# A change to a kernel

A Trainium2 kernel in Tile for eight cores. Each change is traced through the code before it is run; then its result is given, and at the end why.

## The inputs

From the reference program:

~~~python
kernel_name = 'mk_macaron_d1_jaxref_r4_5c4b86'
~~~

The reference program's inputs, by name, type and shape, before any split over the cores:

~~~text
L0_attn_x: bfloat16 [2, 2048, 256]
L0_attn_W_dq: bfloat16 [256, 64]
L0_attn_W_uq: bfloat16 [64, 256]
L0_attn_W_dkv: bfloat16 [256, 64]
L0_attn_W_uk: bfloat16 [64, 256]
L0_attn_W_uv: bfloat16 [64, 256]
L0_attn_W_o: bfloat16 [256, 256]
L0_ffn_wqkv: bfloat16 [2, 256, 1536]
L0_ffn_q_scale: bfloat16 [2, 64]
L0_ffn_k_scale: bfloat16 [2, 64]
L0_ffn_wo: bfloat16 [2, 512, 256]
L0_ffn_ln_g: bfloat16 [2, 256]
L0_ffn_ln_b: bfloat16 [2, 256]
L0_ffn_w1: bfloat16 [2, 256, 1364]
L0_ffn_b1: bfloat16 [2, 1364]
L0_ffn_w2: bfloat16 [2, 682, 256]
L0_ffn_b2: bfloat16 [2, 256]
~~~

## The kernel

This version passes the check below. Parts that the changes do not touch are left out, as marked.

~~~python
import ml_dtypes
import numpy as np
import concourse.bass as bass
from concourse import mybir
A = mybir.ActivationFunctionType
O = mybir.AluOpType
X = mybir.AxisListType.X
F16 = mybir.dt.float16
F32 = mybir.dt.float32
BF = mybir.dt.bfloat16
GROUP = [list(range(8))]
T = 512
HALO = 128
# ... lines 14 to 22 left out
def _tables():
# ... lines 24 to 26 left out
    pos = np.arange(-HALO, T, dtype=np.float64)
    ang = pos[None] * inv[:, None]
    sc = base[:, None] ** ((pos[None] - 192) / 64)
    cq, sq = 8.0 * np.cos(ang) * sc, 8.0 * np.sin(ang) * sc
    ck, sk = np.cos(ang) / sc, np.sin(ang) / sc
    rep = lambda t: np.tile(t, (4, 1))
    rope = np.stack([rep(cq), rep(sq), rep(ck), rep(sk)], 1).astype(np.float32)
    eye = np.eye(128)
    kk, qq = np.arange(128)[:, None], np.arange(128)[None]
    tri = np.where(kk <= qq, 0.0, NEG)
# ... lines 37 to 39 left out
    mats = np.concatenate([m.astype(np.float64) for m in (eye, eye - 1 / 256, -np.ones((128, 128)) / 256, np.ones((128, 128)) / 256, blk, -eye / MSC, tri.T, tri, kbias)], 1)
    return rope.astype(np.float16), mats.astype(ml_dtypes.bfloat16)
class Net:
    def __init__(self, tc, ins, outs, P, PS):
        self.tc, self.nc, self.ins, self.outs, self.P, self.PS = tc, tc.nc, ins, outs, P, PS
    def big(self, dt=F32, shape=None):
        return self.PS.tile(shape or [128, 2, 512], dt, name="big", tag="big", bufs=self.nbig)
    def one(self, dt=F32, shape=None):
        return self.PS.tile(shape or [128, 512], dt, name="one", tag="one", bufs=self.none)
    def tmp(self, shape, dt, tag, bufs=2):
        return self.P.tile(shape, dt, name=tag, tag=tag, bufs=bufs)
    def keep(self, shape, dt, name):
        return self.P.tile(shape, dt, name=name, tag=name, bufs=1)
    def after(self, inst, prev, why):
        self.tc.add_manual_dep(inst.ins, prev.ins.name, mybir.DependencyInfo(mybir.DependencyClass.NoSync, mybir.DependencyReason.DATA), reason=why)
    def setup(self):
        nc, ins, keep = self.nc, self.ins, self.keep
        rope, mats = _tables()
        nc.scalar.preload_act_table_set("natural_log_exp_and_others")
        xin = keep([128, 4, 256], BF, "xin")
        nc.sync.dma_start(out=xin[:], in_=ins["L0_attn_x"].rearrange("a (t p) d -> p (a t) d", p=128))
        self.xin = xin
        matb = keep([128, 1025], BF, "matb")
# ... lines 63 to 65 left out
        self.eyeb, self.cen, self.mcen, self.var1, self.blk, self.meye = [mat(i) for i in range(6)]
        self.triq, self.trik = mat(6), mat(7)
        self.tri2 = matb[:, None, 768:1024].rearrange("p a (b c) -> p a b c", b=2).to_broadcast([128, 2, 2, 128])
        self.raw, self.wqkv, self.wqk = [], [], []
        wsrc = [ins["L0_ffn_wqkv"][l].rearrange("(k p) f -> p k f", p=128) for l in range(2)]
        self.raw = [self.tmp([128, 2, 1024], BF, "raw", 2) for l in range(2)]
        self.wqkv = [keep([128, 2, 512], BF, f"wv{l}") for l in range(2)]
        nc.sync.dma_start(out=self.raw[0][:], in_=wsrc[0][:, :, 0:1024])
        rows = keep([48, 128], BF, "rows")
        nc.gpsimd.memset(rows[:], 0.0)
        for n, r in (("L0_ffn_q_scale", 0), ("L0_ffn_k_scale", 4)):
            nc.gpsimd.dma_start(out=rows[r:r + 4, :].rearrange("r (j d) -> r j d", j=4), in_=ins[n].rearrange("l (h d) -> (l h) d", h=2)[:, None, :].to_broadcast([4, 4, 32]))
        for n, r in (("L0_ffn_ln_g", 8), ("L0_ffn_ln_b", 12), ("L0_ffn_b2", 16)):
            nc.gpsimd.dma_start(out=rows[r:r + 4, :], in_=ins[n].rearrange("l (k p) -> (l k) p", p=128))
        b1d = ins["L0_ffn_b1"]
        for l in range(2):
            for g in range(2):
                nc.gpsimd.dma_start(out=rows[20 + 11 * l + 5 * g:25 + 11 * l + 5 * g, :], in_=b1d[l, 682 * g:682 * g + 640].rearrange("(c p) -> c p", p=128))
            nc.gpsimd.dma_start(out=rows[30 + 11 * l:31 + 11 * l, :].rearrange("r (g f) -> r g f", g=2)[:, :, 0:42], in_=b1d[l:l + 1, :].rearrange("l (g f) -> l g f", g=2)[:, :, 640:682])
        ropef = keep([128, 4, HALO + T], F16, "ropef")
        rope_d = nc.inline_tensor(rope)
        nc.scalar.dma_start(out=ropef[:], in_=rope_d[:, :, :])
        self.ropef = ropef
        cst = keep([128, 4], F32, "cst")
        flag_d = nc.inline_tensor(np.tile(np.array([0, 1, 1, 1, 0, 1, 1, 1], np.float32)[:, None], (1, 128)))
        pid = nc.scalar.partition_id()
        nc.scalar.dma_start(out=cst[:, 3:4], in_=flag_d[bass.ds(pid, 1), :].rearrange("a p -> p a"))
        nc.vector.memset(cst[:, 1:2], 1e-5)
        nc.vector.memset(cst[:, 2:3], 1e-30)
        self.kbias, self.eps, self.tiny, self.flag = cst[:, 0:1], cst[:, 1:2], cst[:, 2:3], cst[:, 3:4]
        nc.scalar.dma_start(out=self.wqkv[0][:], in_=wsrc[0][:, :, 1024:1536])
# ... lines 97 to 103 stand in the diff
        eye16 = keep([128, 128], F16, "eye16")
        nc.vector.tensor_copy(eye16[:], self.eyeb)
        self.eye16 = eye16[:]
        nc.vector.tensor_copy(cst[:, 0:1], matb[:, 1024:1025])
        self.x16 = keep([128, 2, 1 + HALO + T], F16, "x16")
# ... lines 109 to 116 stand in the diff
        self.hT = keep([128, 6, T], F16, "hT")
        nc.gpsimd.memset(self.hT[:, 5, :], 0.0)
        self.load_x()
        self.cols = keep([128, 48], F32, "cols")
        self.colb = keep([128, 48], BF, "colb")
        tp = self.one(BF, [128, 48])
        nc.tensor.transpose(tp[:], rows[:], self.eyeb[0:48, 0:48])
        nc.vector.tensor_copy(self.cols[:], tp[:])
        nc.vector.tensor_copy(self.colb[:], tp[:])
        self.b2 = lambda l, k: self.cols[:, 16 + 2 * l + k:17 + 2 * l + k]
        self.prep_qk(0)
    def prep_qk(self, l):
        nc, keep = self.nc, self.keep
        wp = keep([128, 2, 2, 2, 2, 128], BF, f"wqk{l}")
# ... lines 131 to 145 stand in the diff
        eng.dma_start(out=self.w1b[l][:], in_=ins["L0_ffn_w1"][l].rearrange("(k p) f -> p k f", p=128))
        eng.dma_start(out=self.wo[l][:], in_=ins["L0_ffn_wo"][l].rearrange("(k p) f -> p k f", p=128))
        nc.gpsimd.memset(self.w2[l][:, 5, :], 0.0)
        eng.dma_start(out=self.w2[l][:, 0:5, :], in_=ins["L0_ffn_w2"][l, 0:640].rearrange("(k p) f -> p k f", p=128))
        eng.dma_start(out=self.w2[l][0:42, 5, :], in_=ins["L0_ffn_w2"][l, 640:682])
    def prep_ff(self, l):
        nc, keep, w1b = self.nc, self.keep, self.w1b[l]
        w1 = keep([128, 2, 11, 128], F16, f"w1s{l}")
        w1p = keep([128, 2, 128], BF, f"w1p{l}")
        nc.gpsimd.memset(w1p[:], 0.0)
        for g in range(2):
            nc.gpsimd.tensor_copy(w1p[:, :, 64 * g:64 * g + 42], w1b[:, :, 682 * g + 640:682 * g + 682])
        for k in range(2):
            lg = self.cols[:, 8 + 2 * l + k:9 + 2 * l + k]
            nc.vector.tensor_scalar(w1[:, k, 0:10, :].rearrange("p (g c) f -> p g (c f)", g=2), w1b[:, k, :].rearrange("p (g f) -> p g f", g=2)[:, :, 0:640], lg, None, op0=O.mult)
            nc.vector.tensor_scalar(w1[:, k, 10, :], w1p[:, k, :], lg, None, op0=O.mult)
        pb = self.one()
        for c in range(11):
            for k in range(2):
                if c < 10:
                    o = 128 * c if c < 5 else 682 + 128 * (c - 5)
                    lh = w1b[:, k, o:o + 128]
                else:
                    lh = w1p[:, k, :]
                nc.tensor.matmul(pb[:, c:c + 1], lh, self.colb[:, 12 + 2 * l + k:13 + 2 * l + k], start=(k == 0), stop=(k == 1))
        b1 = keep([128, 11], F32, f"b1{l}")
        nc.vector.tensor_tensor(b1[:], pb[:, 0:11], self.cols[:, 20 + 11 * l:31 + 11 * l], op=O.add)
        self.w1[l], self.b1[l] = w1, b1
    def load_mla(self):
        nc, ins, keep = self.nc, self.ins, self.keep
        wd = keep([128, 2, 128], BF, "wd")
        nc.sync.dma_start(out=wd[:, :, 0:64], in_=ins["L0_attn_W_dq"].rearrange("(k p) f -> p k f", p=128))
        nc.sync.dma_start(out=wd[:, :, 64:128], in_=ins["L0_attn_W_dkv"].rearrange("(k p) f -> p k f", p=128))
        wu = keep([128, 2, 64], BF, "wu")
        wuv = keep([128, 2, 32], BF, "wuv")
        nc.gpsimd.memset(wu[:], 0.0)
        nc.gpsimd.memset(wuv[:], 0.0)
        for h in range(2):
            nc.sync.dma_start(out=wu[0:64, h, 32 * h:32 * h + 16], in_=ins["L0_attn_W_uq"][:, 16 * h:16 * h + 16])
        nc.sync.dma_start(out=wu[64:128, 0, :].rearrange("p (h d) -> p h d", h=2)[:, :, 0:16], in_=ins["L0_attn_W_uk"].rearrange("p (h d) -> p h d", h=2))
        nc.sync.dma_start(out=wuv[64:128, :, 0:16], in_=ins["L0_attn_W_uv"].rearrange("p (h d) -> p h d", h=2))
        nc.gpsimd.tensor_scalar(wu[0:64], wu[0:64], 0.25, None, op0=O.mult)
        woA = keep([128, 2, 256], BF, "woA")
        nc.sync.dma_start(out=woA[:], in_=ins["L0_attn_W_o"].rearrange("(k p) f -> p k f", p=128))
# ... lines 190 to 213 stand in the diff
        nc.gpsimd.tensor_copy(send[:], self.x16[:, :, T:T + 129])
        ev = self.tmp([128, 8, 2, 129], F16, "hev", 1)
        with tc.collective(replica_groups=GROUP, shared_outs=[ev[:]], sems=1) as cc:
            (recv,) = cc.sems
            cc.remote_dma_broadcast_einops(ev[:], send[:], remote_sem=recv, repeat="R p k f -> S p R k f")
            cc.wait_inc(recv, 16, acquire=[ev[:]])
        slot = (nc.vector.partition_id() + 7) % 8
        nc.vector.tensor_scalar(self.x16[:, :, 0:129], ev[:, bass.ds(slot, 1), :, :].rearrange("p a k f -> p (a k) f"), self.flag, None, op0=O.mult)
    def col_exchange(self):
        nc, tc = self.nc, self.tc
        send = self.tmp([128, 2], F16, "csend")
        nc.vector.tensor_copy(send[:, 0:1], self.xm16[:, 1, T:T + 1])
        nc.vector.tensor_copy(send[:, 1:2], self.xm16[:, 1, T:T + 1])
        ev = self.tmp([128, 8, 2], F16, "cev")
        with tc.collective(replica_groups=GROUP, shared_outs=[ev[:]], sems=1) as cc:
            (recv,) = cc.sems
            cc.remote_dma_broadcast_einops(ev[:], send[:], remote_sem=recv, repeat="R p f -> S p R f")
# ... lines 231 to 239 stand in the diff
        for h in range(2):
            nc.tensor.matmul(ss[:], self.blk, sq[:, h, :], start=(h == 0), stop=(h == 1))
        rn = self.tmp([128, w], F32, "rs")
# ... lines 243 to 327 stand in the diff
        for k in range(2):
            nc.tensor.matmul(ps[:], self.xcols(k, 128 * (t - 1), 128), self.wqkv[l][:, k, :], start=(k == 0), stop=(k == 1))
        nc.scalar.activation(self.vA[:, t, :, 0:64], ps[:].rearrange("p (h d) -> p h d", h=8), A.Copy)
    def attend(self, i0):
# ... lines 332 to 353 stand in the diff
            for h in range(8):
                pr = probs[h // 2]
                ov = o[:, h // 4, 65 * (h % 4):65 * (h % 4) + 65]
                for kt in range(2):
                    nc.tensor.matmul(ov, pr[:, 2 * (h % 2) + qi, kt, :], self.vA[:, i0 + qi + kt, h, :], start=(kt == 0), stop=(kt == 1))
            rl = self.tmp([128, 2, 4], F32, "rl")
            og = o[:, :, 0:260].rearrange("p b (h d) -> p b h d", h=4)
            nc.vector.reciprocal(rl[:], og[:, :, :, 64])
            ot = self.tmp([128, 2, 4, 64], F16, "o16")
            nc.vector.tensor_tensor(ot[:], og[:, :, :, 0:64], rl[:, :, :, None].to_broadcast([128, 2, 4, 64]), op=O.mult)
            tp = self.one(F16, [128, 4, 128])
            for k in range(4):
                nc.tensor.transpose(tp[:, k, :], ot[:].rearrange("p b h d -> p (b h d)")[:, 128 * k:128 * k + 128], self.eye16)
            i = i0 + qi
            nc.vector.tensor_copy(self.oT[:, :, 128 * i:128 * i + 128], tp[:])
    def own16(self):
# ... lines 370 to 391 stand in the diff
        c16 = self.keep([128, T], F16, "c16")
        nc.scalar.activation(c16[:], cp[:], A.Copy)
        call = self.tmp([128, 8, T], F16, "wide", 1)
        with tc.collective(replica_groups=GROUP, shared_outs=[call[:]], sems=1) as cc:
            (recv,) = cc.sems
            cc.remote_dma_broadcast_einops(call[:], c16[:], remote_sem=recv, repeat="R p f -> S p R f")
            cc.wait_inc(recv, 16, acquire=[call[:]])
        self.QT = QT = [self.tmp([128, 2048], F16, "QT0", 1), self.tmp([128, 2048], F16, "oT", 1)]
        self.KT = KT = self.keep([128, 2048], F16, "KT")
        self.VT = VT = self.keep([128, 2, 16, 64], BF, "VT")
        wuv = self.wuv[:].rearrange("p h d -> p (h d)")
        for qb in range(4):
            sl = slice(512 * qb, 512 * qb + 512)
            qs = self.big()
            ks = self.one()
            for b in range(2):
                nc.tensor.matmul(ks[64 * b:64 * b + 64, :], self.wu[64:128, 0, :], call[64:128, 4 * b + qb, :], start=True, stop=True)
                for h in range(2):
                    nc.tensor.matmul(qs[64 * b:64 * b + 64, h, :], self.wu[0:64, h, :], call[0:64, 4 * b + qb, :], start=True, stop=True)
            nc.scalar.activation(KT[:, sl], ks[:], A.Identity, bias=self.kbias)
            nc.vector.tensor_copy(QT[0][:, sl], qs[:, 0, :])
            nc.scalar.activation(QT[1][:, sl], qs[:, 1, :], A.Copy)
        for b in range(2):
            for hf in range(2):
                pv = self.one()
                for kt in range(8):
                    nc.tensor.matmul(pv[:, 64 * kt:64 * kt + 64], call[64:128, 4 * b + 2 * hf + kt // 4, 128 * (kt % 4):128 * (kt % 4) + 128], wuv[64:128, :], start=True, stop=True)
                nc.vector.tensor_copy(VT[:, b, 8 * hf:8 * hf + 8, :], pv[:].rearrange("p (t d) -> p t d", t=8))
        nc.gpsimd.memset(VT[:].rearrange("p b t (h d) -> p (b t h) d", h=2)[:, :, 16:17], 1.0)
        self.mp = [self.keep([128, 2, 4, 32], BF, f"mp{i}") for i in range(4)]
        for t in self.mp:
# ... lines 423 to 431 stand in the diff
                    for f in lst[len(lst) * i // n:len(lst) * (i + 1) // n]:
                        f()
        orecv = self.keep([128, 4, 256], F16, "orecv")
        od = self.keep([128, 8, 4, 32], F16, "od")
        with tc.collective(replica_groups=GROUP, shared_outs=[od[:]], sems=1) as cc:
            (recv,) = cc.sems
# ... lines 438 to 444 stand in the diff
                nc.tensor.transpose(tp[:, 128 * t:128 * t + 128], orecv[:, t, 128 * k:128 * k + 128], self.eye16)
            nc.scalar.activation(oT[:, k, :], tp[:], A.Copy)
        ps = self.big()
        for m in range(2):
# ... lines 449 to 461 stand in the diff
                for j in range(2):
                    r = slice(64 * j, 64 * j + 64)
                    nc.tensor.matmul(s[:, j, 0:w], QT[g2][r, 128 * i:128 * i + 128], KT[r, 512 * kb:512 * kb + w], start=True, stop=True, skip_group_check=True)
                if kb == nkb - 1:
                    for j in range(2):
                        nc.tensor.matmul(s[:, j, w - 128:w], self.eyeb, self.triq, start=False, stop=True, skip_group_check=True)
                nc.vector.tensor_reduce(mx[:, 2 * g2:2 * g2 + 2, kb:kb + 1], s[:, :, 0:w], axis=X, op=O.max)
            def fold(nkb=nkb, mx=mx, mp=mp):
                for h in range(2):
                    nc.vector.tensor_reduce(mp[:, h, h::2, 16:17], mx[:, 2 * h:2 * h + 2, 0:nkb], axis=X, op=O.max)
            steps += [lambda kb=kb, g2=g2, f=scores: f(kb, g2) for kb in range(nkb) for g2 in range(2)]
            steps.append(fold)
        def augment():
            q = slice(256 * qb, 256 * qb + 256)
            for h in range(2):
# ... lines 477 to 483 stand in the diff
    def mla_out(self, qb):
        nc, QT, KT, VT = self.nc, self.QT, self.KT, self.VT
# ... lines 486 to 504 stand in the diff
                state["ov"] = self.PS.tile([128, 256], F32, name="acc", tag="acc", bufs=1)
            ov = state["ov"]
            pr = state[m, g2]
            for kk in range(2):
                kt = 2 * m + kk
                lo = 0 if m < last or kk == 0 else 128
                for j in range(2):
                    g = 2 * j + g2
                    nc.tensor.matmul(ov[32 * g:32 * g + 32, lo:256], VT[:, j, kt, 32 * g2:32 * g2 + 32], pr[:, j, 256 * kk:256 * kk + 256 - lo], start=(kt == 0), stop=True, skip_group_check=True)
        def finish():
            of = self.tmp([128, 256], F32, "of", 1)
            nc.scalar.activation(of[:], state["ov"][:], A.Copy)
            tp = self.one(shape=[128, 2, 4, 32])
            for t in range(2):
                nc.tensor.transpose(tp[:, t, :, :].rearrange("p g d -> p (g d)"), of[:, 128 * t:128 * t + 128], self.eye32)
            rl = self.tmp([128, 2, 4], F32, "rl2")
            nc.vector.reciprocal(rl[:], tp[:, :, :, 16])
            qb2, t0 = qb // 2, 2 * (qb % 2)
            for b in range(2):
                dst = self.osend[:, 4 * b + qb2, t0:t0 + 2, :].rearrange("p t (h d) -> p t h d", h=2)
                nc.vector.tensor_tensor(dst, tp[:, :, 2 * b:2 * b + 2, 0:16], rl[:, :, 2 * b:2 * b + 2, None].to_broadcast([128, 2, 2, 16]), op=O.mult)
        units = [(m, g2) for m in range(last + 1) for g2 in range(2)]
# ... lines 527 to 533 left out
        steps.append(finish)
        return steps
    def finish(self):
        nc, tc = self.nc, self.tc
        z = self.tmp([128, 2, T], BF, "zb")
        nc.scalar.activation(z[:], self.x32[:], A.Copy)
        zt = self.keep([128, 4, 256], BF, "zt")
        for t in range(4):
            tp = self.one(BF, [128, 256])
            for k in range(2):
                nc.tensor.transpose(tp[:, 128 * k:128 * k + 128], z[:, k, 128 * t:128 * t + 128], self.eyeb)
            nc.vector.tensor_copy(zt[:, t, :], tp[:])
        every = self.tmp([128, 8, 4, 256], BF, "wide", 1)
        with tc.collective(replica_groups=GROUP, shared_outs=[every[:]], sems=1) as cc:
            (recv,) = cc.sems
            cc.remote_dma_broadcast_einops(every[:], zt[:], remote_sem=recv, repeat="R p t f -> S p R t f")
            cc.wait_inc(recv, 16, acquire=[every[:]])
        nc.sync.dma_start(out=self.outs[0].rearrange("a (s t p) d -> p (a s) t d", p=128, t=4), in_=every[:])
    def load_x(self):
        nc = self.nc
        tp = self.big(BF, [128, 2, 512])
        for t in range(4):
            for k in range(2):
                nc.tensor.transpose(tp[:, k, 128 * t:128 * t + 128], self.xin[:, t, 128 * k:128 * k + 128], self.eyeb)
        nc.vector.tensor_copy(self.x32[:], tp[:])
def kernel(tc, ins, outs):
    with tc.sbuf_pool(name="sb", bufs=1) as P:
        n = Net(tc, ins, outs, P, None)
        def stage(name, nbig, none, *fs):
            with tc.psum_pool(name=name, bufs=1) as PS:
# ... lines 564 to 569 stand in the diff
~~~

## The check

Each version is built for the chip and then run in the instruction-level simulator with its race detector on. The run must end, and the outputs must be finite and agree with the reference within bounds. A version can fail by a data race, a semaphore race, a deadlock, NaN or inf, wrong values, a read of memory that it has not written, or a refusal by the build. The simulator fills memory that was never written with NaN and refuses most reads of bytes that still belong to an earlier tile. Tile gives a tile its slot at its first write; tiles of one tag take their slots in the order in which the code first writes them, while other ready work may be reordered; a deadlock over slots is found when the kernel is built. The race detector takes semaphore waits and drains, with what follows from them, as order. Queue order serves between TensorE's matmuls and transposes, except in the row-tile case below; on another engine it does not order a compute instruction's write after an earlier compute instruction's read, whatever the distance. It also counts as data races, when nothing orders them, two engines on one PSUM bank and 32-partition quadrant, reads included; two matmuls from different row tiles of one tiling mode into one bank and quadrant; and two Pool instructions in which different Q7 cores both read or both write the same 16 partitions, the cores being counted from each operand's start partition. A wait on an engine's compute instruction covers its earlier compute instructions. Most reads of SBUF or PSUM bytes last written under another tensor's name are refused, padding included.

## Change 1, to the kernel above

~~~diff
--- before.py
+++ after.py
@@ -97,7 +97,7 @@
         self.wo = [keep([128, 4, 256], BF, f"wo{l}") for l in range(2)]
         self.w2 = [keep([128, 6, 256], BF, f"w2{l}") for l in range(2)]
         self.w1, self.b1, self.w1b = [None, None], [None, None], [None, None]
-        self.wqk, self.tq, self.tk = [None, None], [None, None], [None, None]
+        self.wqk, self.tab, self.tah = [None, None], [None, None], [None, None]
         self.load_ff(0, nc.sync)
         nc.sync.dma_start(out=self.raw[1][:], in_=wsrc[1][:, :, 0:1024])
         nc.scalar.dma_start(out=self.wqkv[1][:], in_=wsrc[1][:, :, 1024:1536])
@@ -109,8 +109,7 @@
         self.xm16 = keep([128, 2, 1 + T], F16, "xm16")
         self.r32 = keep([128, 2, T], F32, "r32")
         self.x32 = keep([128, 2, T], F32, "x32")
-        self.qT = [keep([128, 2, T], F16, f"qT{p}") for p in range(2)]
-        self.kT = [keep([128, 2, HALO + T], F16, f"kT{p}") for p in range(2)]
+        self.QK = [keep([128, 2, 2, HALO + T], F16, f"QK{p}") for p in range(2)]
         self.vA = keep([128, 5, 8, 65], F16, "vA")
         nc.vector.memset(self.vA[:, 1:5, :, 64:65], 1.0)
         nc.vector.tensor_copy(self.vA[:, 0, :, 64:65], self.flag[:, None, :].to_broadcast([128, 8, 1]))
@@ -131,15 +130,16 @@
         for two in range(2):
             nc.vector.tensor_copy(wp[:].rearrange("p k w q t (h d) -> p (k w q) t h d", h=4)[:, :, two, :, :],
                                   self.raw[l][:].rearrange("p k (w h t d) -> p (k w) h t d", w=4, h=4, t=2)[:, :, :, two, :])
-        tq = keep([128, 2, 2, T], F16, f"tq{l}")
-        tk = keep([128, 2, 2, HALO + T], F16, f"tk{l}")
+        eng = nc.vector if l == 0 else nc.gpsimd
+        tab = keep([128, 2, 2, 2, T], F16, f"tab{l}")
+        tah = keep([128, 2, 2, HALO], F16, f"tah{l}")
         for t in range(2):
             for h in range(2):
-                nc.vector.tensor_scalar(tk[:, t, h, :], self.ropef[:, 2 + t, :], self.cols[:, 4 + 2 * l + h:5 + 2 * l + h], None, op0=O.mult)
-        for t in range(2):
-            for h in range(2):
-                nc.vector.tensor_scalar(tq[:, t, h, :], self.ropef[:, t, HALO:], self.cols[:, 2 * l + h:2 * l + h + 1], None, op0=O.mult)
-        self.wqk[l], self.tq[l], self.tk[l] = wp, tq, tk
+                cq, ck = self.cols[:, 2 * l + h:2 * l + h + 1], self.cols[:, 4 + 2 * l + h:5 + 2 * l + h]
+                eng.tensor_scalar(tab[:, t, h, 0, :], self.ropef[:, t, HALO:], cq, None, op0=O.mult)
+                eng.tensor_scalar(tab[:, t, h, 1, :], self.ropef[:, 2 + t, HALO:], ck, None, op0=O.mult)
+                eng.tensor_scalar(tah[:, t, h, :], self.ropef[:, 2 + t, 0:HALO], ck, None, op0=O.mult)
+        self.wqk[l], self.tab[l], self.tah[l] = wp, tab, tah
     def load_ff(self, l, eng):
         nc, ins = self.nc, self.ins
         self.w1b[l] = self.tmp([128, 2, 1364], BF, "w1b", 1)
@@ -190,24 +190,25 @@
         eye32 = keep([128, 128], F32, "eye32")
         nc.gpsimd.tensor_copy(eye32[:], self.eyeb)
         self.wd, self.wu, self.wuv, self.woA, self.eye32 = wd, wu, wuv, woA, eye32[:]
-    def norm(self, src):
-        nc = self.nc
-        xc = self.big()
+    def norm(self, src, w):
+        nc = self.nc
+        xc = self.big() if w == T else self.one(shape=[128, 2, w])
         for k in range(2):
             nc.tensor.matmul(xc[:, k, :], self.cen, src(k), start=True, stop=False)
             nc.tensor.matmul(xc[:, k, :], self.mcen, src(1 - k), start=False, stop=True)
-        sq = self.tmp([128, 2, T], BF, "sq")
+        sq = self.tmp([128, 2, w], BF, "sq")
         nc.scalar.activation(sq[:], xc[:], A.Square)
-        va = self.one()
+        va = self.one(shape=[128, w])
         for k in range(2):
             nc.tensor.matmul(va[:], self.var1, sq[:, k, :], start=(k == 0), stop=(k == 1))
-        rs = self.tmp([128, T], F32, "rs")
+        rs = self.tmp([128, w], F32, "rs")
         nc.scalar.activation(rs[:], va[:], A.Ln, bias=self.eps)
-        nc.scalar.activation(rs[:], rs[:], A.Exp, scale=-0.5)
-        return xc, rs
-    def normed(self, src, out):
-        xc, rs = self.norm(src)
-        self.nc.vector.tensor_tensor(out, xc[:], rs[:, None, :].to_broadcast([128, 2, T]), op=O.mult)
+        last = nc.scalar.activation(rs[:], rs[:], A.Exp, scale=-0.5)
+        return xc, rs, last
+    def normed(self, src, out, w):
+        xc, rs, last = self.norm(src, w)
+        self.nc.vector.tensor_tensor(out, xc[:], rs[:, None, :].to_broadcast([128, 2, w]), op=O.mult)
+        return last
     def halo_exchange(self):
         nc, tc = self.nc, self.tc
         send = self.tmp([128, 2, 129], F16, "hsend")
@@ -231,9 +232,8 @@
             cc.wait_inc(recv, 16, acquire=[ev[:]])
         slot = (nc.vector.partition_id() + 7) % 8
         nc.vector.tensor_scalar(self.xm16[:, 1, 0:1], ev[:, bass.ds(slot, 1), 0:1].rearrange("p a f -> p (a f)"), self.flag, None, op0=O.mult)
-    def rope(self, ps, dst, tab, n, groups):
-        nc = self.nc
-        w = groups * n
+    def rope(self, ps, w, cos, sin, dst):
+        nc = self.nc
         sq = self.tmp([128, 2, w], BF, "sq")
         nc.scalar.activation(sq[:], ps, A.Square)
         ss = self.one(shape=[128, w])
@@ -243,85 +243,115 @@
         nc.scalar.activation(rn[:], ss[:], A.Ln, bias=self.tiny)
         nc.scalar.activation(rn[:], rn[:], A.Exp, scale=-0.5)
         qn = self.tmp([128, 2, w], F16, "qn")
-        for h in range(2):
-            nc.vector.scalar_tensor_tensor(qn[:, h, :], rn[:], 1e12, ps[:, h, :], op0=O.min, op1=O.mult)
+        nc.vector.scalar_tensor_tensor(qn[:], rn[:, None, :].to_broadcast([128, 2, w]), 1e12, ps, op0=O.min, op1=O.mult)
         m1 = self.tmp([128, 2, w], F16, "m1")
         m2 = self.tmp([128, 2, w], F16, "m2")
-        for h in range(2):
-            v = lambda t: t[:, h, :].rearrange("p (g n) -> p g n", g=groups)
-            c = tab[:, 0, h, None, :].to_broadcast([128, groups, n])
-            s = tab[:, 1, h, None, :].to_broadcast([128, groups, n])
-            nc.vector.tensor_tensor(v(m1), v(qn), c, op=O.mult)
-            nc.gpsimd.tensor_tensor(v(m2), v(qn), s, op=O.mult)
-        for g in range(groups):
-            sl = slice(g * n, g * n + n)
-            nc.vector.tensor_tensor(dst(g)[:, 0, :], m1[:, 0, sl], m2[:, 1, sl], op=O.subtract)
-            nc.vector.tensor_tensor(dst(g)[:, 1, :], m1[:, 1, sl], m2[:, 0, sl], op=O.add)
+        v = lambda t: t[:].rearrange("p h (g n) -> p h g n", g=2)
+        nc.vector.tensor_tensor(v(m1), v(qn), cos, op=O.mult)
+        nc.gpsimd.tensor_tensor(v(m2), v(qn), sin, op=O.mult)
+        dst(0, v(m1)[:, 0], v(m2)[:, 1], O.subtract)
+        dst(1, v(m1)[:, 1], v(m2)[:, 0], O.add)
     def qk_w(self, l, which, p, half, k):
         return self.wqk[l][:, k, which, p, half, :]
     def xcols(self, k, lo, n):
         c = 129 + lo - k
         return self.x16[:, k, c:c + n]
-    def layer(self, l):
-        nc = self.nc
-        for p in range(2):
-            for which, dst, tab, off in ((1, self.kT[p], self.tk[l][:, :, :, HALO:], HALO), (0, self.qT[p], self.tq[l], 0)):
-                ps = self.big()
-                for h in range(2):
-                    for k in range(2):
-                        nc.tensor.matmul(ps[:, h, :], self.qk_w(l, which, p, h, k), self.xcols(k, 0, T), start=(k == 0), stop=(k == 1))
-                self.rope(ps, lambda g, dst=dst, off=off: dst[:, :, off:off + T], tab, T, 1)
-        for t in range(1, 5):
-            self.vproj(l, t)
-        ps = self.big(shape=[128, 2, 256])
+    def proj(self, l, p, hf):
+        nc, o = self.nc, 256 * hf
+        ps = self.big()
+        for h in range(2):
+            for qk in range(2):
+                for k in range(2):
+                    nc.tensor.matmul(ps[:, h, 256 * qk:256 * qk + 256], self.qk_w(l, qk, p, h, k), self.xcols(k, o, 256), start=(k == 0), stop=(k == 1))
+        tab = self.tab[l]
+        def dst(h, a, b, op):
+            nc.vector.tensor_tensor(self.QK[p][:, h, :, HALO + o:HALO + o + 256], a, b, op=op)
+        self.rope(ps[:], 512, tab[:, 0, :, :, o:o + 256], tab[:, 1, :, :, o:o + 256], dst)
+    def proj_halo(self, l):
+        nc = self.nc
+        ps = self.one(shape=[128, 2, 256])
         for h in range(2):
             for p in range(2):
                 for k in range(2):
                     nc.tensor.matmul(ps[:, h, 128 * p:128 * p + 128], self.qk_w(l, 1, p, h, k), self.xcols(k, -HALO, HALO), start=(k == 0), stop=(k == 1))
-        self.rope(ps, lambda g: self.kT[g][:, :, 0:HALO], self.tk[l][:, :, :, 0:HALO], HALO, 2)
+        tah = self.tah[l]
+        def dst(h, a, b, op):
+            for p in range(2):
+                nc.vector.tensor_tensor(self.QK[p][:, h, 1, 0:HALO], a[:, p, :], b[:, p, :], op=op)
+        bc = lambda t: tah[:, t, :, None, :].to_broadcast([128, 2, 2, HALO])
+        self.rope(ps[:], 256, bc(0), bc(1), dst)
+    def layer(self, l):
+        nc = self.nc
+        self.oT = self.tmp([128, 4, T], F16, "oT", 1)
+        self.proj_halo(l)
         self.vproj(l, 0)
-        self.oT = self.tmp([128, 4, T], F16, "oT", 1)
-        for i0 in (2, 0):
-            self.attend(i0)
-        if self.w1[l] is None:
-            if l == 1:
-                self.load_ff(1, nc.sync)
-                self.load_mla()
-            self.prep_ff(l)
-            if l == 0:
-                self.prep_qk(1)
-        wo = self.big()
-        for m in range(2):
+        for hf in range(2):
+            for p in range(2):
+                self.proj(l, p, hf)
+            for t in (1, 2):
+                self.vproj(l, 2 * hf + t)
+            self.attend(2 * hf)
+            self.wo_half(l, hf)
+            if hf == 0 and self.w1[l] is None:
+                if l == 1:
+                    self.load_ff(1, nc.sync)
+                    self.load_mla()
+                self.prep_ff(l)
+                if l == 0:
+                    self.prep_qk(1)
+        self.col_exchange()
+        h16, last = [None, None], None
+        for hf in (1, 0):
+            h16[hf] = self.tmp([128, 2, 256], F16, "h16")
+            o = 256 * hf
+            last = self.normed(lambda k: self.xm16[:, k, 1 - k + o:1 - k + o + 256], h16[hf][:], 256)
+        for hf in (1, 0):
+            last = self.feed(l, hf, h16[hf], last)
+            if hf == 0:
+                pre = nc.scalar.preload_act_table_set("natural_log_exp_and_others")
+                self.after(pre, last, "table set after the last gelu")
+            self.feed_out(l, hf)
+            if hf == 1 and l == 0:
+                self.halo_exchange()
+    def wo_half(self, l, hf):
+        nc, sl = self.nc, slice(256 * hf, 256 * hf + 256)
+        wo = self.one(shape=[128, 2, 256])
+        for m in (1, 0):
             for k in range(4):
-                nc.tensor.matmul(wo[:, m, :], self.wo[l][:, k, 128 * m:128 * m + 128], self.oT[:, k, :], start=(k == 0), stop=(k == 3))
-        for m in (1, 0):
-            nc.vector.tensor_tensor(self.r32[:, m, :], wo[:, m, :], self.r32[:, m, :], op=O.add)
-            nc.scalar.activation(self.xm16[:, m, 1:1 + T], self.r32[:, m, :], A.Copy)
-        self.col_exchange()
-        h16 = self.tmp([128, 2, T], F16, "h16")
-        self.normed(lambda k: self.xm16[:, k, 1 - k:1 - k + T], h16[:])
+                nc.tensor.matmul(wo[:, m, :], self.wo[l][:, k, 128 * m:128 * m + 128], self.oT[:, k, sl], start=(k == 0), stop=(k == 3))
+        nc.vector.tensor_tensor(self.r32[:, :, sl], wo[:], self.r32[:, :, sl], op=O.add)
+        nc.scalar.activation(self.xm16[:, :, 1 + 256 * hf:257 + 256 * hf], self.r32[:, :, sl], A.Copy)
+    def feed(self, l, hf, h16, prev):
+        nc, sl, b1 = self.nc, slice(256 * hf, 256 * hf + 256), self.b1[l]
         mm = lambda c, out: [nc.tensor.matmul(out, self.w1[l][:, k, c, :], h16[:, k, :], start=(k == 0), stop=(k == 1)) for k in range(2)]
-        b1 = self.b1[l]
         for c in (10, 0, 1, 2, 3, 4):
-            gg = self.tmp([128, T], F16, "gg", 3)
+            gg = self.tmp([128, 256], F16, "gg", 3)
+            ps = self.one(shape=[128, 2, 256])
             if c == 10:
-                ps = self.one()
-                mm(10, ps[:])
-                nc.scalar.activation(gg[0:42, :], ps[64:106, :], A.Gelu, bias=b1[64:106, 10:11])
-                nc.vector.scalar_tensor_tensor(self.hT[0:42, 5, :], ps[0:42, :], b1[0:42, 10:11], gg[0:42, :], op0=O.add, op1=O.mult)
+                mm(10, ps[:, 0, :])
+                g = nc.scalar.activation(gg[0:42, :], ps[64:106, 0, :], A.Gelu, bias=b1[64:106, 10:11])
+                nc.vector.scalar_tensor_tensor(self.hT[0:42, 5, sl], ps[0:42, 0, :], b1[0:42, 10:11], gg[0:42, :], op0=O.add, op1=O.mult)
+                if prev is not None:
+                    self.after(g, prev, "gelu after the other table set")
             else:
-                ps = self.big()
                 mm(5 + c, ps[:, 1, :])
                 mm(c, ps[:, 0, :])
-                last = nc.scalar.activation(gg[:], ps[:, 1, :], A.Gelu, bias=b1[:, 5 + c:6 + c])
-                nc.vector.scalar_tensor_tensor(self.hT[:, c, :], ps[:, 0, :], b1[:, c:c + 1], gg[:], op0=O.add, op1=O.mult)
-        pre = nc.scalar.preload_act_table_set("natural_log_exp_and_others")
-        self.after(pre, last, "table set after the last gelu")
-        y = self.big()
+                g = nc.scalar.activation(gg[:], ps[:, 1, :], A.Gelu, bias=b1[:, 5 + c:6 + c])
+                nc.vector.scalar_tensor_tensor(self.hT[:, c, sl], ps[:, 0, :], b1[:, c:c + 1], gg[:], op0=O.add, op1=O.mult)
+                if prev is not None:
+                    self.after(g, prev, "gelu after the other table set")
+        return g
+    def feed_out(self, l, hf):
+        nc, sl = self.nc, slice(256 * hf, 256 * hf + 256)
+        y = self.one(shape=[128, 2, 256])
         for m in range(2):
             for k in range(6):
-                nc.tensor.matmul(y[:, m, :], self.w2[l][:, k, 128 * m:128 * m + 128], self.hT[:, k, :], start=(k == 0), stop=(k == 5))
-            nc.vector.scalar_tensor_tensor(self.r32[:, m, :], y[:, m, :], self.b2(l, m), self.r32[:, m, :], op0=O.add, op1=O.add)
+                nc.tensor.matmul(y[:, m, :], self.w2[l][:, k, 128 * m:128 * m + 128], self.hT[:, k, sl], start=(k == 0), stop=(k == 5))
+            nc.vector.scalar_tensor_tensor(self.r32[:, m, sl], y[:, m, :], self.b2(l, m), self.r32[:, m, sl], op0=O.add, op1=O.add)
+        if l == 0:
+            nc.scalar.activation(self.own16()[:, :, sl], self.r32[:, :, sl], A.Copy)
+        else:
+            nc.vector.scalar_tensor_tensor(self.x32[:, :, sl], self.r32[:, :, sl], 0.5, self.x32[:, :, sl], op0=O.mult, op1=O.add)
     def vproj(self, l, t):
         nc = self.nc
         ps = self.one()
@@ -332,22 +362,18 @@
         nc = self.nc
         probs = []
         for p in range(2):
-            ss = [self.big(), self.big()]
             for jj in range(2):
+                s = self.big()
                 for j in range(2):
-                    nc.tensor.matmul(ss[jj][:, j, :].rearrange("p (a b c) -> p a b c", a=2, b=2), self.eyeb, self.tri2, start=True, stop=True, skip_group_check=True)
-            for qi in range(2):
-                for kt in range(2):
-                    c = 256 * qi + 128 * kt
-                    i = i0 + qi
+                    nc.tensor.matmul(s[:, j, :].rearrange("p (a b c) -> p a b c", a=2, b=2), self.eyeb, self.tri2, start=True, stop=True, skip_group_check=True)
+                for kt, i, c, n in ((i0, i0, 0, 128), (i0 + 1, i0, 128, 256), (i0 + 2, i0 + 1, 384, 128)):
                     for h in range(2):
-                        for g in range(4):
-                            r = slice(32 * g, 32 * g + 32)
-                            nc.tensor.matmul(ss[g // 2][:, g % 2, c:c + 128], self.kT[p][r, h, 128 * (i + kt):128 * (i + kt) + 128],
-                                             self.qT[p][r, h, 128 * i:128 * i + 128], start=False, stop=True, skip_group_check=True)
-            for jj in range(2):
+                        for j in range(2):
+                            r = slice(64 * jj + 32 * j, 64 * jj + 32 * j + 32)
+                            nc.tensor.matmul(s[:, j, c:c + n], self.QK[p][r, h, 1, 128 * kt:128 * kt + 128],
+                                             self.QK[p][r, h, 0, HALO + 128 * i:HALO + 128 * i + n], start=False, stop=True, skip_group_check=True)
                 pr = self.tmp([128, 4, 2, 128], BF, "probs", 7)
-                nc.scalar.activation(pr[:].rearrange("p a b c -> p (a b c)"), ss[jj][:].rearrange("p a b -> p (a b)"), A.Exp)
+                nc.scalar.activation(pr[:].rearrange("p a b c -> p (a b c)"), s[:].rearrange("p a b -> p (a b)"), A.Exp)
                 probs.append(pr)
         for qi in range(2):
             o = self.big()
@@ -370,22 +396,23 @@
         return self.x16[:, :, 129:129 + T]
     def ffn(self):
         nc = self.nc
-        t16 = self.tmp([128, 2, T], F16, "h16")
+        t16 = self.tmp([128, 2, T], F16, "t16", 1)
         nc.scalar.activation(t16[:], self.x32[:], A.Copy)
-        xc, rs = self.norm(lambda k: t16[:, k, :])
-        rb = rs[:, None, :].to_broadcast([128, 2, T])
-        nc.vector.tensor_tensor(self.r32[:], xc[:], rb, op=O.mult)
+        for hf in (1, 0):
+            sl = slice(256 * hf, 256 * hf + 256)
+            xc, rs, _ = self.norm(lambda k: t16[:, k, sl], 256)
+            nc.vector.tensor_tensor(self.r32[:, :, sl], xc[:], rs[:, None, :].to_broadcast([128, 2, 256]), op=O.mult)
+            nc.scalar.activation(self.own16()[:, :, sl], self.r32[:, :, sl], A.Copy)
+            if hf == 1:
+                self.halo_exchange()
         for l in range(2):
-            nc.scalar.activation(self.own16(), self.r32[:], A.Copy)
-            self.halo_exchange()
             self.layer(l)
-        nc.vector.scalar_tensor_tensor(self.x32[:], self.r32[:], 0.5, self.x32[:], op0=O.mult, op1=O.add)
     def mla(self):
         nc, tc = self.nc, self.tc
-        x1 = self.tmp([128, 2, T], F16, "h16")
+        x1 = self.tmp([128, 2, T], F16, "t16", 1)
         nc.scalar.activation(x1[:], self.x32[:], A.Copy)
-        y = self.tmp([128, 2, T], F16, "h16")
-        self.normed(lambda k: x1[:, k, :], y[:])
+        y = self.tmp([128, 2, T], F16, "y16", 1)
+        self.normed(lambda k: x1[:, k, :], y[:], T)
         cp = self.one()
         for k in range(2):
             nc.tensor.matmul(cp[:], self.wd[:, k, :], y[:, k, :], start=(k == 0), stop=(k == 1))
@@ -423,9 +450,10 @@
             nc.gpsimd.memset(t[:], 0.0)
         self.osend = osend = self.keep([128, 8, 4, 32], F16, "osend")
         work = []
-        for qb in range(9):
-            p1 = self.mla_max(qb) if qb < 8 else []
-            p2 = self.mla_out(qb - 1) if qb else []
+        order = [2, 4, 6, 7, 5, 3, 1, 0]
+        for t in range(9):
+            p1 = self.mla_max(order[t], t) if t < 8 else []
+            p2 = self.mla_out(order[t - 1]) if t else []
             n = max(len(p1), len(p2))
             for i in range(n):
                 for lst in (p2, p1):
@@ -438,7 +466,7 @@
             cc.remote_dma_broadcast_einops(od[:], osend[:], remote_sem=recv, rearrange="R p S t d -> S p R t d")
             cc.wait_inc(recv, 16, acquire=[od[:]])
         nc.vector.tensor_copy(orecv[:].rearrange("p t (r d) -> p r t d", r=8), od[:])
-        oT = self.tmp([128, 2, T], F16, "h16")
+        oT = self.tmp([128, 2, T], F16, "y16", 1)
         for k in range(2):
             tp = self.one(F16, [128, 512])
             for t in range(4):
@@ -449,13 +477,13 @@
             for k in range(2):
                 nc.tensor.matmul(ps[:, m, :], self.woA[:, k, 128 * m:128 * m + 128], oT[:, k, :], start=(k == 0), stop=(k == 1))
         nc.vector.tensor_tensor(self.x32[:], ps[:], self.x32[:], op=O.add)
-    def mla_max(self, qb):
+    def mla_max(self, qb, turn):
         nc, QT, KT = self.nc, self.QT, self.KT
         steps = []
         for i in (2 * qb, 2 * qb + 1):
             nkb = i // 4 + 1
             mx = self.tmp([128, 4, 4], F32, "mx", 3)
-            mp = self.mp[i % 4]
+            mp = self.mp[2 * (turn % 2) + i % 2]
             def scores(kb, g2, i=i, nkb=nkb, mx=mx):
                 w = 512 if kb < nkb - 1 else 128 * (i % 4 + 1)
                 s = self.big()
@@ -477,7 +505,7 @@
                 qa = self.one(shape=[128, 256])
                 nc.tensor.matmul(qa[:], self.eye16, QT[h][:, q], start=True, stop=True, skip_group_check=True)
                 for t in range(2):
-                    nc.tensor.matmul(qa[:, 128 * t:128 * t + 128], self.mp[(2 * qb + t) % 4][:, h].rearrange("p a b -> p (a b)"), self.meye, start=False, stop=True, skip_group_check=True)
+                    nc.tensor.matmul(qa[:, 128 * t:128 * t + 128], self.mp[2 * (turn % 2) + t][:, h].rearrange("p a b -> p (a b)"), self.meye, start=False, stop=True, skip_group_check=True)
                 nc.scalar.activation(QT[h][:, q], qa[:], A.Copy)
         steps.append(augment)
         return steps
@@ -486,19 +514,20 @@
         last = qb
         state = {}
         def probs(m, g2):
-            s = self.big()
+            s = [self.one(), self.one()]
             w = 512 if m < last else 384
             for kk in range(2):
                 kt = 2 * m + kk
                 lo = 0 if m < last or kk == 0 else 128
                 for j in range(2):
                     r = slice(64 * j, 64 * j + 64)
-                    nc.tensor.matmul(s[:, j, 256 * kk:256 * kk + 256 - lo], KT[r, 128 * kt:128 * kt + 128], QT[g2][r, 256 * qb + lo:256 * qb + 256], start=True, stop=True, skip_group_check=True)
+                    nc.tensor.matmul(s[j][:, 256 * kk:256 * kk + 256 - lo], KT[r, 128 * kt:128 * kt + 128], QT[g2][r, 256 * qb + lo:256 * qb + 256], start=True, stop=True, skip_group_check=True)
                 if m == last:
                     for j in range(2):
-                        nc.tensor.matmul(s[:, j, 256 * kk:256 * kk + 128], self.eyeb, self.trik, start=False, stop=True, skip_group_check=True)
+                        nc.tensor.matmul(s[j][:, 256 * kk:256 * kk + 128], self.eyeb, self.trik, start=False, stop=True, skip_group_check=True)
             pr = self.tmp([128, 2, 512], BF, "probs", 7)
-            nc.scalar.activation(pr[:, :, 0:w], s[:, :, 0:w], A.Exp)
+            for j in range(2):
+                nc.scalar.activation(pr[:, j, 0:w], s[j][:, 0:w], A.Exp)
             state[m, g2] = pr
         def values(m, g2):
             if "ov" not in state:
@@ -564,6 +593,6 @@
                 n.PS, n.nbig, n.none = PS, nbig, none
                 for f in fs:
                     f()
-        stage("ps0", 3, 2, n.setup, n.ffn)
-        stage("ps1", 3, 1, n.mla)
-        stage("ps2", 3, 2, n.ffn, n.finish)
+        stage("ps0", 2, 4, n.setup, n.ffn)
+        stage("ps1", 2, 3, n.mla)
+        stage("ps2", 2, 4, n.ffn, n.finish)
~~~

### Trace

1. The diff, hunk by hunk.
 - `tq`, `tk` become `tab`, `tah`.
 - `qT`, `kT` become `QK[p]`, [128, 2, 2, 640] F16.
 - `prep_qk` fills the tables, on Pool for l=1.
 - `norm` and `normed` take a width and return the last Exp.
 - `rope` takes `cos`, `sin` and a `dst` callback.
 - `layer` is split into `proj`, `proj_halo`, `wo_half`, `feed` and `feed_out`, in halves of 256 tokens.
 - `attend` uses one `big` per (p, jj) and merges the two query tiles that share a key tile.
 - `ffn` normalises by halves and sends the halo early. Tags `t16` and `y16` replace some uses of `h16`.
 - The MLA order is permuted, with `mp` indexed by turn. `mla_out` uses two `one` tiles.
 - PSUM counts are now 2/4, 2/3, 2/4.

2. PSUM space. A `big` is two banks. ps0: 2*2+4 = 8. ps1: 2*2+3+1 (`acc`) = 8. ps2: 8. All fit the eight banks.

3. Tables and `QK`. `tab[:, t, h, 0]` holds `ropef[t]` times the q scale, and `tab[:, t, h, 1]` holds `ropef[2 + t]` times the k scale. `proj` puts qk=0 in columns 0:256 and qk=1 in 256:512 of bank h. `v(m1)` is [128, 2, 2, 256], and `tab[:, 0, :, :, o:o + 256]` is [128, h, qk, 256]. These match. `dst(0, ...)` forms m1[0]-m2[1] and `dst(1, ...)` forms m1[1]+m2[0], as before. In the halo w=256, so n=128 and `bc(0)` is [128, 2, 2, 128], also matching. The merged `scalar_tensor_tensor` has one PSUM tensor (`ps`) and one SBUF tensor (`rn`), within the one-PSUM-input limit. Pool's new `tensor_scalar` work touches only SBUF.

4. Does `attend` still compute the same scores? For i0=0 the list is (0,0,0,128), (1,0,128,256), (2,1,384,128).
 - Columns 0:128 are query 0, key tile 0.
 - Columns 128:256 are query 0, key tile 1.
 - Columns 256:384 are query 1, key tile 1.
 - Columns 384:512 are query 1, key tile 2.
 Those are the old (qi, kt) cells. For i0=2 the key tiles are 2, 3, 4. Queries sit at HALO+128*i, where `proj` wrote them. Bank j of each `s` is written by row tile 64*jj+32*j only, plus the full-array mask matmul, so no two row tiles of one mode share a bank.

5. Are the bytes ready for the first half? `proj` with hf=0 writes QK columns 128:384, `proj_halo` writes 0:128 of the k part, and `vproj` gives tiles 0, 1, 2. The reads need key tiles 0 to 2 and queries 0 and 1. They are ready. For hf=1, tiles 3 and 4 are added. The q part's columns 0:128 are never read.

6. Several groups in one bank: `wo_half`, `feed`, `feed_out` and the narrow `norm` put two groups side by side. Each group finishes before the next `start=True`. By the Trainium skill's PSUM page, `first_mm` clears the bits over the bank but not the data, so the finished half survives. The operands of ACT and DVE on these tiles follow all the matmuls in code, and Tile serialises same-bank pairs of engines.

7. Halo send before the other half is ready: the send reads `x16[:, :, T:T+129]`, columns 512 to 640. `own16()` with hf=1 writes columns 385 to 640. They are covered. The `xm16` reads for hf=1 begin at column 256 for k=1, written by `wo_half` with hf=0, and column 0 comes from `col_exchange`.

8. Moved loads: who writes each weight before `layer` reads it? The old `layer` ran both `attend` calls, then the block with `self.load_ff(1, nc.sync)`, and only then the matmuls on `self.wo[l]`. The new body is, in order:
 `self.attend(2 * hf)`
 `self.wo_half(l, hf)`
 `if hf == 0 and self.w1[l] is None:` then `self.load_ff(1, nc.sync)`.
 For l=0, `setup` has already called `self.load_ff(0, nc.sync)`, so `wo[0]` has its DMA. The first trip is good.

9. For l=1 in stage ps0: `self.w1[1]` is None, so `load_ff(1)` has not run. The trip hf=0 reaches `wo_half(1, 0)`, which issues `self.wo[l][:, k, 128 * m:128 * m + 128]` as the stationary operand, m=1, k=0 first. Is `wo[1]` written anywhere earlier? `self.wo = [keep([128, 4, 256], BF, f"wo{l}") for l in range(2)]` only names the tiles. The sole printed write is `eng.dma_start(out=self.wo[l][:], ...)` inside `load_ff`. `setup` afterwards loads `raw[1]` and `wqkv[1]`, not `wo[1]`. The omitted lines 63 to 65 precede the creation of `self.wo`, so they cannot fill it.

10. Could Tile reorder the DMA in front of the matmul? Dependencies come from code order. The load is traced after the read, so it becomes a write after a read and must follow it. This holds on every schedule and every core. For hf=1 the load has come, and in stage ps2 both are present, but the first pass is already spoiled.

11. The other weights of l=1: `w1` and `b1` come from `prep_ff(1)` before `feed`, `w2[1]` is loaded before `feed_out`, and `wqk[1]`, `tab[1]`, `tah[1]` come from `prep_qk(1)` in layer 0. Only `wo[1]` is too early.

12. MLA. `order` holds each of 0 to 7 once, and `mla_out(order[t - 1])` follows its `augment` of the previous turn. `mp[2 * (turn % 2) + i % 2]` agrees with `mp[2 * (turn % 2) + t]`, as i=2*qb+t. Bank `s[j]` receives only row tile 64*j. `x1` and `y` now have separate tags, and the later `oT` on `y16` follows the last read of `y`. No fault is seen here.

13. Table ordering. Each gelu gets a NoSync edge to an earlier scalar instruction, so the edges point backward in code and form no cycle. Loads of sets affect cost only, given the pass that places them.

14. Weighing. The rewritten attention, banks and halo hold. The certain fault is the matmul of `wo_half(1, 0)` on `wo1` before any write. It should be met as a read of never-written memory in the simulator. NaN onward in `r32` would be its consequence, the next likeliest label.

Verdict before the run: it reads memory that it has not written, or goes out of bounds (chance of passing: 3 in 100).

### Result

The version was refused by the build.

~~~text
ValueError: Not enough space for pool "sb" with 208.375 kb per partition, max_allocated=0 in MemoryType.SB. There was 207.8740234375 kb per partition left
Pool allocated at kernel.py:656
~~~

## Trying a fix

The build asks 208.375 kb per partition for pool "sb"; 207.8740234375 kb are left, about 0.501 kb short. Per partition, `QK` takes 10240 bytes against 9216 for `qT` and `kT`. `h16` falls from 4096 to 2048, but `t16` and `y16` add 4096. `gg` falls from 3072 to 1536. The tables stay at 18432. The net is +1536 bytes, and the separate `y16` tag sets it off. A repair must free 513 bytes. `y` and the later `oT` can use `t16`: each follows the former tile's last read, and this frees 2048 without touching the halves. Step 9 also holds: `wo_half(1, 0)` reads `wo[1]` before `load_ff(1, nc.sync)`, so `wo_half` must follow the load block, as the old projection did.

~~~diff
--- before.py
+++ after.py
@@ -292,5 +292,4 @@
                 self.vproj(l, 2 * hf + t)
             self.attend(2 * hf)
-            self.wo_half(l, hf)
             if hf == 0 and self.w1[l] is None:
                 if l == 1:
@@ -300,4 +299,5 @@
                 if l == 0:
                     self.prep_qk(1)
+            self.wo_half(l, hf)
         self.col_exchange()
         h16, last = [None, None], None
@@ -412,5 +412,5 @@
         x1 = self.tmp([128, 2, T], F16, "t16", 1)
         nc.scalar.activation(x1[:], self.x32[:], A.Copy)
-        y = self.tmp([128, 2, T], F16, "y16", 1)
+        y = self.tmp([128, 2, T], F16, "t16", 1)
         self.normed(lambda k: x1[:, k, :], y[:], T)
         cp = self.one()
@@ -467,5 +467,5 @@
             cc.wait_inc(recv, 16, acquire=[od[:]])
         nc.vector.tensor_copy(orecv[:].rearrange("p t (r d) -> p r t d", r=8), od[:])
-        oT = self.tmp([128, 2, T], F16, "y16", 1)
+        oT = self.tmp([128, 2, T], F16, "t16", 1)
         for k in range(2):
             tp = self.one(F16, [128, 512])
~~~

The pool falls to 206.375 kb, about 1.5 kb below the limit. The write of `y` needs `xc`, whose matmuls are the last readers of `x1`, so the single slot cannot deadlock; `oT` comes after the `cp` matmuls. `wo[1]` now has its DMA before its first read. The build stopped before simulation, so a hidden race, a slot cycle among the `one` tiles or wrong values could still show. The printed code gives no sign of one. Chance of passing: 80 in 100.

The patched version passed the check.

The pass confirms that the pool fits with `y` and `oT` on `t16` and that nothing the space refusal hid stops this version; it was not run on a chip. The patch cures both faults, though no run tested the `wo_half` move alone. It gives up the separate `y16` slot and the place of `wo_half(l, 0)` before the preparation block. Calling `load_ff(1, nc.sync)` earlier would be another place to mend.

## Why change 1 failed

The message reports that pool `sb` does not fit in what is left per partition. Its tags must fit there together, each taking its largest tile times its bufs. Before the change the pool needed 1.5 kb less, about 206.875 kb, and fitted with about 1 kb to spare. For the second fault, a load traced after a read cannot supply that read. The old `layer` was protected because its projection stood after the load block.

On a chip. The build refuses this version, so no program exists and nothing reaches a chip.

The trace in hindsight. No step added up SBUF. Step 2 counted only PSUM ("All fit the eight banks"), and step 12 noted that "`x1` and `y` now have separate tags" without giving those tags their 2048 bytes each. The growth could be counted from the printed shapes, and the Trainium skill's SBUF page leaves roughly 208 KiB usable per partition. A kernel that keeps this many tiles called for a count of the whole pool.

Steps 8 to 11 describe a real second fault. The build stopped on space, so how that read would be reported was not run. Step 14 called this read the certain fault without ranking it against a refusal over space.

Step 6 has a false sentence: not all the ACT and DVE reads "follow all the matmuls in code". In `feed_out` the `scalar_tensor_tensor` on `y[:, m, :]` stands inside the loop over `m`, so the read of half 0 comes before the matmuls of half 1 in the same bank. That is harmless here, because Tile serialises the two engines on the bank and the `start=True` of half 1 leaves the data of half 0 in place. Step 12 says that "Bank `s[j]` receives only row tile 64*j", which is false when `m == last`: the full-array matmul of `self.trik` writes that bank too. Queue order serves there, since the bank still takes no two row tiles of one mode.

To carry over. When a change adds pool tags or splits one tag into several in a kernel that nearly fills SBUF, add up every tag as largest tile times bufs and compare the total with the limit before ranking faults met at run time.
